# A change to a kernel

A Trainium2 kernel in raw Bass. Each change is traced through the code before it is run; then its result is given, and at the end why.

## The inputs

From the reference program:

~~~python
kernel_name = 'mk_perceiver_d1_seqx_r4_3c84a5'
~~~

The reference program's inputs, by name, type and shape:

~~~text
x: float32 [1, 128, 256]
ctx_1024: float32 [1, 12544, 256]
L0_xattn_Wq: float32 [256, 256]
L0_xattn_bq: float32 [256]
L0_xattn_Wk: float32 [256, 256]
L0_xattn_bk: float32 [256]
L0_xattn_Wv: float32 [256, 256]
L0_xattn_bv: float32 [256]
L0_xattn_Wo: float32 [256, 256]
L0_xattn_bo: float32 [256]
L0_attn_wg_w: float32 [256, 256]
L0_attn_wg_b: float32 [256]
L0_attn_wq_w: float32 [256, 256]
L0_attn_wq_b: float32 [256]
L0_attn_wk_w: float32 [256, 256]
L0_attn_wk_b: float32 [256]
L0_attn_wv_w: float32 [256, 256]
L0_attn_wv_b: float32 [256]
L0_attn_out_w: float32 [256, 256]
L0_attn_out_b: float32 [256]
L0_ffn_attn_norm_w: float32 [256]
L0_ffn_ffn_norm_w: float32 [256]
L0_ffn_wq: float32 [256, 256]
L0_ffn_wk: float32 [256, 256]
L0_ffn_wv: float32 [256, 256]
L0_ffn_wo: float32 [256, 256]
L0_ffn_router_w: float32 [256, 8]
L0_ffn_w1: float32 [8, 256, 512]
L0_ffn_w3: float32 [8, 256, 512]
L0_ffn_w2: float32 [8, 512, 256]
L0_ffn_freqs_cis: float32 [512, 16]
~~~

## The kernel

This version passes the check below. Parts that the changes do not touch are left out, as marked.

~~~python
from contextlib import ExitStack
import concourse.bass as bass
from concourse import mybir
F32 = mybir.dt.float32
F32R = mybir.dt.float32r
I32 = mybir.dt.int32
ALU = mybir.AluOpType
ACT = mybir.ActivationFunctionType
AX_X = mybir.AxisListType.X
P = 128
D = 256
DC = D // P
H = 16
HD = D // H
VW = HD + 1
PAIRS = H // 2
KEYS = 12544
BLOCKS = 7
CHUNKS = KEYS // P // BLOCKS
STEPS = CHUNKS // 2
HALF = CHUNKS // 2
GROUPS = 4
GH = H // GROUPS
EXPERTS = 8
INNER = 512
IC = INNER // P
SCALE = 0.25
MASKED = -4.0e9
EPS_LN, EPS_RMS, EPS_Z = 1e-5, 1e-6, 1e-6
WEIGHTS = ["xq", "xk", "xv", "xo", "aq", "ak", "av", "ag", "ao", "fq", "fk", "fv", "fo"]
BIASES = ["bxq", "bxk", "bxv", "bxo", "baq", "bak", "bav", "bag", "bao", "anw", "fnw"]
C_ID, C_BM, C_CA, C_HM, C_MM, C_LT = 0, 128, 256, 384, 392, 408
C_N = C_LT + EXPERTS * EXPERTS
COUNTING = [
    "ch_ready",
    "cl_ready",
    "kv_done",
    "kvf_ready",
    "kh_ready",
    "kl_ready",
    "val_ready",
    "kt_done",
    "kt_ready",
    "mx_done",
    "mx_read",
    "curmax_ready",
    "mparts_ready",
    "mt_done",
    "qmat_ready",
    "bmax_ready",
    "sc_done",
    "exp_ready",
    "pv_done",
    "part_ready",
]
ONCE = [
    "pool_setup", "dve_ident", "dve_pvzero", "act_wkvh", "dve_wkvl",
    "dve_xn", "pe_xnT", "dve_xnT", "pe_q", "dve_qparts", "pe_qT", "dve_qmat", "act_qmat",
    "dve_dmax", "act_bw", "pe_partT", "dve_partT_read",
    "dve_att", "pe_attT", "dve_attT", "pe_xo",
    "dve_a_xn", "pe_a_xnT", "dve_a_xnT", "pe_a_proj", "dve_a_neg", "act_a_exp", "dve_a_qkv",
    "pe_a_qT", "pe_a_kv", "dve_a_kvr", "pe_a_num", "dve_a_out", "pe_a_outT", "dve_a_outT", "pe_a_o",
# ... lines 63 to 69 left out
LOADS = ["ld_x", "ld_const", "ld_q", "ld_kv", "ld_ctx0", "ld_ctx1", "ld_small", "ld_experts0",
         "ld_experts1", "ld_experts2", "ld_experts3", "experts_loaded", "stored"]
def perceiver_layer(nc, dr, out):
    ctx = ExitStack()
    with ctx:
        def sb(name, shape, dt=F32):
            return ctx.enter_context(nc.sbuf_tensor(name, shape, dt))
        S = {n: ctx.enter_context(nc.semaphore(n)) for n in COUNTING + ONCE + LOADS + ["dve_chain"]}
        x = sb("x_in", [P, D])
        w = {n: sb("w_" + n, [P, DC, D]) for n in WEIGHTS}
        router = sb("router", [P, DC, EXPERTS])
        bias = sb("bias", [P, len(BIASES), D])
        const = sb("const", [P, C_N])
        freqs = sb("freqs", [P, HD])
        ident_r = sb("ident_r", [P, P], F32R)
        ones = sb("ones", [P, 1])
        parts = sb("parts", [P, BLOCKS, GROUPS * P])
        bmax = sb("bmax", [P, BLOCKS, H])
        small = sb("small", [P, 512])
        xn = sb("xn", [P, D])
        xnT = sb("xnT", [P, DC, P])
        ARENA = 142 * 1024
        at = [(nc.sbuf_base + 31) // 32 * 32]
        arena_end = at[0] + ARENA
        sb("arena", [P, ARENA // 4])
        arena_start = at[0]
        def place(name, shape, dt=F32):
            size = 4
            for n in shape[1:]:
                size *= n
            h = nc.alloc_sbuf_tensor_at(name, shape, dt, offset=at[0])
            at[0] += (size + 31) // 32 * 32
            assert at[0] <= arena_end, (name, at[0] - arena_end)
            return h
        kT = place("kT", [P, STEPS, PAIRS, 2 * P], F32R)
        ctxT = place("ctxT", [P, CHUNKS, DC, P])
        kparts = [place(f"kparts{i}", [P, PAIRS, P], F32R) for i in range(2)]
# ... lines 107 to 110 left out
        kbias = place("kbias", [P, 2, D])
        probs = [place(f"probs{i}", [P, GH, P]) for i in range(GROUPS)]
        qmat = place("qmat", [P, H, P], F32R)
        qparts = place("qparts", [P, H, 96], F32R)
        stepmax = place("stepmax", [P, STEPS, H])
        curmax = place("curmax", [P, H])
        maxparts = place("maxparts", [P, P], F32R)
        at[0] = arena_start
        w3 = place("w3", [P, EXPERTS, DC, INNER])
# ... lines 120 to 126 left out
        kbd = place("kbd", [P, DC, H // DC, P])
        oT = place("oT", [P, GROUPS, P])
        vaug = place("vaug", [P, H, VW])
        kvr = place("kvr", [P, DC, P + H // DC])
# ... lines 131 to 133 left out
        B = [ctx.enter_context(nc.psum_tensor(f"bank{i}", [P, 512], F32)) for i in range(8)]
        kv_bank, kt_bank, mx_bank, sc_bank, pv_bank = B[0], B[1], B[2:4], B[4:7], B[7]
        ident = const[:, C_ID:C_ID + P]
        def kv_of(j):
            return sc_bank[2] if j % CHUNKS == 1 else kv_bank
        def bv(first, n=1):
            i = BIASES.index(first)
            return bias[:, i:i + n, :]
        def per_head(v, n):
            return v.unsqueeze(2).broadcast_to([v.shape[0], v.shape[1], n])
        def over_heads(v, n):
            return v.unsqueeze(1).broadcast_to([v.shape[0], n, v.shape[1]])
        block = ctx.enter_context(nc.Block())
        @block.sync
        def _(sp):
            def ctx_load(b, half):
                if not isinstance(b, int) or b > 0:
                    sp.wait_ge(S["cl_ready"], b * CHUNKS - CHUNKS + HALF * (half + 1))
                sp.dma_start(ctxT[:, HALF * half:HALF * (half + 1), :, :],
                             dr["ctxT"][b, half]).then_inc(S[f"ld_ctx{half}"], 16)
            def weight(name):
                return w[name][:, :, :], dr["w_" + name].rearrange("(c p) n -> p c n", p=P)
            sp.dma_start(x[:, :], dr["x"]).then_inc(S["ld_x"], 16)
            sp.dma_start(const[:, :], dr["const"]).then_inc(S["ld_const"], 16)
            sp.dma_start(*weight("xq")).then_inc(S["ld_q"], 16)
            for n, name in enumerate(BIASES):
                sp.dma_start(bias[:, n, :], dr[name].partition_broadcast(P)).then_inc(S["ld_q"], 16)
            sp.dma_start(*weight("xk")).then_inc(S["ld_kv"], 16)
            sp.dma_start(*weight("xv")).then_inc(S["ld_kv"], 16)
            ctx_load(0, 0)
            ctx_load(0, 1)
            for name in WEIGHTS[3:]:
                sp.dma_start(*weight(name)).then_inc(S["ld_small"], 16)
            sp.dma_start(router[:, :, :], dr["router"].rearrange("(c p) n -> p c n", p=P)).then_inc(S["ld_small"], 16)
            sp.dma_start(freqs[:, :], dr["freqs"][0:P, :]).then_inc(S["ld_small"], 16)
            with sp.Fori(1, BLOCKS, 1) as b:
                ctx_load(b, 0)
                ctx_load(b, 1)
            sp.wait_ge(S["pv_done"], BLOCKS * CHUNKS * GROUPS)
            sp.wait_ge(S["part_ready"], BLOCKS)
            for e in range(0, EXPERTS, 2):
                for big, name in ((w1, "w1"), (w3, "w3")):
                    for c in range(DC):
                        sp.dma_start(big[:, e:e + 2, c, :],
                                     dr[name][e:e + 2, c * P:(c + 1) * P, :].rearrange("e p n -> p e n")
                                     ).then_inc(S[f"ld_experts{e // 2}"], 16)
                for i in range(2):
                    sp.dma_start(w2[:, e + i, :, :], dr["w2"][e + i].rearrange("(c p) n -> p c n", p=P)
                                 ).then_inc(S[f"ld_experts{e // 2}"], 16)
            for m in range(EXPERTS // 2):
                sp.wait_ge(S[f"ld_experts{m}"], 16 * (2 * DC + 2))
                sp.sem_inc(S["experts_loaded"], 1)
            sp.wait_ge(S["dve_fin"], 1)
            sp.dma_start(out, fin[:, :]).then_inc(S["stored"], 16)
            sp.wait_ge(S["stored"], 16)
        @block.gpsimd
        def _(pool):
            pool.memset(ones[:, :], 1.0)
            pool.memset(val[:, :, :, HD:VW], 1.0)
            pool.memset(qparts[:, :, :].bitcast(F32), 0.0)
            pool.memset(maxparts[:, :].bitcast(F32), 0.0)
            for i in range(2):
                last = pool.memset(kparts[i][:, :, 96:P].bitcast(F32), 1.0)
            last.then_inc(S["pool_setup"], 1)
            pool.wait_ge(S["ld_q"], 16 * (1 + len(BIASES)))
            def context_low(b, j):
                n = b * CHUNKS + j
                pool.wait_ge(S["ch_ready"], n + 1)
                pool.tensor_tensor(cparts[j % 2][:, 1, :, :], ctxT[:, j % CHUNKS, :, :],
                                   cparts[j % 2][:, 0, :, :].bitcast(F32), ALU.subtract
                                   ).then_inc(S["cl_ready"], 1)
            def low_parts(n, i):
                pool.wait_ge(S["kh_ready"], n + 1)
                pool.tensor_tensor(
                    kparts[i][:, :, 32:64],
                    kvf[i][:, 0, :].rearrange("p (a c) -> p a c", c=32),
                    kparts[i][:, :, 0:32].bitcast(F32), ALU.subtract).then_inc(S["kl_ready"], 1)
            def values(b, j):
                if not isinstance(b, int) or b > 0:
                    pool.wait_ge(S["pv_done"], b * (CHUNKS * GROUPS) - (CHUNKS - j - 1) * GROUPS)
                pool.tensor_tensor(
                    val[:, j, :, 0:HD],
                    kvf[j % 2][:, 1, :].rearrange("p (h d) -> p h d", d=HD),
                    bv("bxv")[:, 0, :].rearrange("p (h d) -> p h d", d=HD), ALU.add).then_inc(S["val_ready"], 1)
            def steps(b, last):
                for s in range(STEPS):
                    if s > 0:
                        values(b, 2 * s - 1)
                    low_parts(b * CHUNKS + 2 * s + 1, 1)
                    if not (last and s == STEPS - 1):
                        context_low(b, 2 * s + 3)
                    values(b, 2 * s)
                    if not (last and s == STEPS - 1):
                        low_parts(b * CHUNKS + 2 * s + 2, 0)
                    if not (last and s >= STEPS - 2):
                        context_low(b, 2 * s + 4)
                values(b, CHUNKS - 1)
# ... lines 231 to 233 left out
            context_low(0, 2)
            steps(0, False)
            with pool.Fori(1, BLOCKS - 1, 1) as b:
                steps(b, False)
            steps(BLOCKS - 1, True)
        @block.scalar
        def _(act):
            def context_high(b, j):
                n = b * CHUNKS + j
                act.wait_ge(S[f"ld_ctx{j % CHUNKS // HALF}"], (b + j // CHUNKS) * 16 + 16)
                if not isinstance(b, int) or n >= 2:
                    act.wait_ge(S["kv_done"], n - 1)
                act.activation(cparts[j % 2][:, 0, :, :], ctxT[:, j % CHUNKS, :, :], ACT.Copy
                               ).then_inc(S["ch_ready"], 1)
            act.wait_ge(S["ld_kv"], 32)
            for i, name in enumerate(("xk", "xv")):
                last = act.activation(wkv[:, 0, :, i * D:(i + 1) * D], w[name][:, :, :], ACT.Copy)
            last.then_inc(S["act_wkvh"], 1)
            context_high(0, 0)
            context_high(0, 1)
            act.wait_ge(S["pe_qT"], GROUPS)
            for g in (1, 3):
                act.activation(qmat[0:96, GH * g:GH * (g + 1), :],
                               B[2 + g][0:96, :].rearrange("p (h q) -> p h q", q=P), ACT.Copy
                               ).then_inc(S["act_qmat"], 1)
            def high_parts(n, i):
                act.wait_ge(S["kvf_ready"], n + 1)
                if not isinstance(n, int) or n >= 2:
                    act.wait_ge(S["kt_done"], 2 * n - 2)
                for seg in (0, 2):
                    last = act.activation(kparts[i][:, :, 32 * seg:32 * seg + 32],
                                          kvf[i][:, 0, :].rearrange("p (a c) -> p a c", c=32), ACT.Copy)
                last.then_inc(S["kh_ready"], 1)
            def exponentials(c, k):
                for k in (k, k + 1):
                    n = c * (CHUNKS * GROUPS) + k
                    act.wait_ge(S["sc_done"], n + 1)
                    if k >= GROUPS:
                        act.wait_ge(S["pv_done"], n - (GROUPS - 1))
                    act.activation(probs[k % GROUPS][:, :, :],
                                   sc_bank[k % 3][:, :].rearrange("p (h q) -> p h q", q=P), ACT.Exp
                                   ).then_inc(S["exp_ready"], 1)
            def steps(b, first, last):
                for s in range(STEPS):
                    if not first:
                        exponentials(b - 1, 8 * s)
                        exponentials(b - 1, 8 * s + 2)
                    high_parts(b * CHUNKS + 2 * s + 1, 1)
                    if not (last and s == STEPS - 1):
                        context_high(b, 2 * s + 3)
                    if not first:
                        exponentials(b - 1, 8 * s + 4)
                        exponentials(b - 1, 8 * s + 6)
                    if not (last and s == STEPS - 1):
                        high_parts(b * CHUNKS + 2 * s + 2, 0)
                    if not (last and s >= STEPS - 2):
                        context_high(b, 2 * s + 4)
            act.wait_ge(S["pool_setup"], 1)
            high_parts(0, 0)
            context_high(0, 2)
            steps(0, True, False)
            with act.Fori(1, BLOCKS - 1, 1) as b:
                steps(b, False, False)
            steps(BLOCKS - 1, False, True)
            for k in range(0, CHUNKS * GROUPS, 2):
                exponentials(BLOCKS - 1, k)
            act.wait_ge(S["dve_dmax"], 1)
            act.activation(bmax[:, :, :], bmax[:, :, :], ACT.Exp).then_inc(S["act_bw"], 1)
            act.wait_ge(S["dve_a_neg"], 1)
            act.activation(tc[:, :], tc[:, :], ACT.Exp)
            act.activation(tb[:, D:2 * D], tb[:, D:2 * D], ACT.Exp, scale=-1.0).then_inc(S["act_a_exp"], 1)
            for g in range(GROUPS):
                act.wait_ge(S["dve_c_sub"], g + 1)
                act.activation(sm[:, GH * g:GH * (g + 1), :], sm[:, GH * g:GH * (g + 1), :], ACT.Exp,
                               scale=SCALE).then_inc(S["act_c_exp"], 1)
            for g in (1, 3):
                act.wait_ge(S["pe_c_pT"], g + 1)
                act.activation(pT[:, GH * g:GH * (g + 1), :],
                               B[g][:, :].rearrange("p (h q) -> p h q", q=P), ACT.Copy).then_inc(S["act_c_pT"], 1)
            act.wait_ge(S["dve_m_sub"], 1)
            act.activation(small[:, 8:16], small[:, 8:16], ACT.Exp).then_inc(S["act_m_exp"], 1)
            def expert(e, i):
                act.wait_ge(S["pe_m_h"], e + 1)
                if not isinstance(e, int) or e >= 2:
                    act.wait_ge(S["dve_m_g"], e - 1)
                act.activation(sig[i], B[i][:, :], ACT.Sigmoid).then_inc(S["act_m_sig"], 1)
                act.wait_ge(S["pe_m_gT"], e + 1)
                if not isinstance(e, int) or e >= 2:
                    act.wait_ge(S["pe_m_down"], e - 1)
                act.activation(gT[i], B[4 + i][:, :], ACT.Copy).then_inc(S["act_m_gT"], 1)
            sig = [sm[:, 4 * i:4 * i + 4, :].rearrange("p a b -> p (a b)") for i in range(2)]
            gT = [pT[:, 4 * i:4 * i + 4, :].rearrange("p a b -> p (a b)") for i in range(2)]
# ... lines 326 to 331 left out
        def _(pe):
            def transpose_d(src, bank, done):
                for c in range(DC):
                    last = pe.transpose(bank[:, c * P:(c + 1) * P], src[:, c * P:(c + 1) * P], ident)
                last.then_inc(S[done], 1)
            def project(srcT, names, bank):
                for i, name in enumerate(names):
                    for c in range(DC):
                        last = pe.matmul(bank[:, i * D:(i + 1) * D], srcT[:, c, :], w[name][:, c, :],
                                         start=(c == 0), stop=(c == DC - 1))
                return last
# ... lines 343 to 346 left out
            pe.wait_ge(S["ld_q"], 16 * (1 + len(BIASES)))
            project(xnT, ["xq"], B[1]).then_inc(S["pe_q"], 1)
            pe.wait_ge(S["dve_qparts"], 1)
            pe.wait_ge(S["dve_ident"], 1)
            pe.wait_ge(S["pool_setup"], 1)
            for g in range(GROUPS):
                for h in range(GH):
                    last = pe.transpose(B[2 + g][0:96, h * P:(h + 1) * P].bitcast(F32R), qparts[:, GH * g + h, :],
                                        ident_r[:, :])
                last.then_inc(S["pe_qT"], 1)
            def keys_values(b, j, some=None):
                n = b * CHUNKS + j
                products = [(a, v, c) for a, v in ((0, 0), (1, 0), (0, 1)) for c in range(DC)]
                if some != 1:
                    pe.wait_ge(S["cl_ready"], n + 1)
                    if j % CHUNKS == 2:
                        pe.wait_ge(S["kvf_ready"], n - 1)
                    elif j != 1 and j != CHUNKS + 1 and j > 0:
                        pe.wait_ge(S["kvf_ready"], n)
                bank = kv_of(j)
                for i, (a, v, c) in enumerate(products):
                    if some is None or i // (len(products) // 2) == some:
                        last = pe.matmul(bank[:, :], cparts[j % 2][:, a, c, :], wkv[:, v, c, :],
                                         start=(i == 0), stop=(i == len(products) - 1))
                if some != 0:
                    last.then_inc(S["kv_done"], 1)
            def turn_keys(b, j, u):
                n = b * CHUNKS + j
                if u == 0:
                    pe.wait_ge(S["kl_ready"], n + 1)
                if u == 1 or not isinstance(b, int) or n > 0:
                    pe.wait_ge(S["kt_ready"], 2 * n + u)
                for p in range(PAIRS // 2):
                    last = pe.transpose(kt_bank[:, p * P:(p + 1) * P].bitcast(F32R),
                                        kparts[j % 2][:, u * (PAIRS // 2) + p, :], ident_r[:, :])
                last.then_inc(S["kt_done"], 1)
            def max_scores(b, s, v):
                m = b * (8 * STEPS) + (8 * s + v)
                pe.wait_ge(S["kt_ready"], b * (2 * CHUNKS) + 4 * s + (3 if v < 4 else 4))
                if not isinstance(b, int) or m >= 2:
                    pe.wait_ge(S["mx_read"], m - 1)
                for a in range(2):
                    last = pe.matmul(mx_bank[v % 2][:, a * 2 * P:(a + 1) * 2 * P], qmat[0:96, 2 * v + a, :],
                                     kT[0:96, s, v, :], start=True, stop=True)
                last.then_inc(S["mx_done"], 1)
            def turn_max(b):
                pe.wait_ge(S["mparts_ready"], b * 2 + 2)
                pe.transpose(mx_bank[0][:, 0:P].bitcast(F32R), maxparts[:, :], ident_r[:, :]).then_inc(S["mt_done"], 1)
            def scores(c, k):
                for k in (k, k + 1):
                    n, g = c * (CHUNKS * GROUPS) + k, k % GROUPS
                    if k < GROUPS:
                        pe.wait_ge(S["qmat_ready"], c * GROUPS + (g + 1))
                    if k >= 3:
                        pe.wait_ge(S["exp_ready"], n - 2)
                    j = k // GROUPS
                    for i in range(2):
                        p = 2 * g + i
                        last = pe.matmul(sc_bank[k % 3][:, i * 2 * P:(i + 1) * 2 * P],
                                         kT[:, j // 2, p, (j % 2) * P:(j % 2 + 1) * P],
                                         qmat[:, 2 * p:2 * p + 2, :], start=True, stop=True)
                    last.then_inc(S["sc_done"], 1)
            def weighted_values(c, k):
                for k in (k, k + 1):
                    j, g = k // GROUPS, k % GROUPS
                    pe.wait_ge(S["exp_ready"], c * (CHUNKS * GROUPS) + k + 1)
                    if g == 0:
                        pe.wait_ge(S["val_ready"], c * CHUNKS + (j + 1))
                    for r in range(GH):
                        last = pe.matmul(pv_bank[32 * r:32 * r + VW, g * P:(g + 1) * P], val[:, j, GH * g + r, :],
                                         probs[g][:, r, :], start=(k == 0), stop=(j == CHUNKS - 1),
                                         skip_group_check=True)
                    last.then_inc(S["pv_done"], 1)
            def quarter(b, s, i, first, last):
                k = 8 * s + 2 * i
                if not first:
                    scores(b - 1, k)
                    if k > 0:
                        weighted_values(b - 1, k - 2)
                turn_keys(b, 2 * s + i // 2, i % 2)
                ms, v = (s, 2 * i - 4) if i >= 2 else (s - 1, 2 * i + 4)
                if ms >= 0 and i != 2:
                    max_scores(b, ms, v)
                if i == 0 and s > 0:
                    keys_values(b, 2 * s + 1)
                if i == 2 and s > 0 and not (last and s == STEPS - 1):
                    keys_values(b, 2 * s + 2)
                if ms >= 0 and i == 2:
                    max_scores(b, ms, v)
                if ms >= 0:
                    max_scores(b, ms, v + 1)
            def steps(b, first, last):
                for s in range(STEPS):
                    for i in range(4):
                        quarter(b, s, i, first, last)
                if not last:
                    keys_values(b, CHUNKS + 1, 0)
                max_scores(b, STEPS - 1, 4)
                if not last:
                    keys_values(b, CHUNKS + 1, 1)
                max_scores(b, STEPS - 1, 5)
                if not first:
                    weighted_values(b - 1, 8 * STEPS - 2)
                max_scores(b, STEPS - 1, 6)
                max_scores(b, STEPS - 1, 7)
                if not last:
                    keys_values(b, CHUNKS + 2)
                turn_max(b)
            pe.wait_ge(S["dve_wkvl"], 2)
            pe.wait_ge(S["dve_pvzero"], 1)
            pe.wait_ge(S["dve_qmat"], 2)
            pe.wait_ge(S["act_qmat"], 2)
            for j in range(3):
                keys_values(0, j)
            steps(0, True, False)
            with pe.Fori(1, BLOCKS - 1, 1) as b:
                steps(b, False, False)
            steps(BLOCKS - 1, False, True)
            for k in range(0, 8 * STEPS, 2):
                scores(BLOCKS - 1, k)
                if k > 0:
                    weighted_values(BLOCKS - 1, k - 2)
            weighted_values(BLOCKS - 1, 8 * STEPS - 2)
            pe.wait_ge(S["part_ready"], BLOCKS)
            for b in range(BLOCKS):
                if b >= 2:
                    pe.wait_ge(S["dve_partT_read"], b - 1)
                for g in range(GROUPS):
                    last = pe.transpose(B[5 + b % 2][:, g * P:(g + 1) * P], parts[:, b, g * P:(g + 1) * P], ident)
                last.then_inc(S["pe_partT"], 1)
            pe.wait_ge(S["dve_att"], 1)
            transpose_d(xn, B[0], "pe_attT")
            pe.wait_ge(S["dve_attT"], 1)
            pe.wait_ge(S["ld_small"], 16 * (len(WEIGHTS) - 3 + 2))
            project(xnT, ["xo"], B[1]).then_inc(S["pe_xo"], 1)
            pe.wait_ge(S["dve_a_xn"], 1)
            transpose_d(xn, B[0], "pe_a_xnT")
            pe.wait_ge(S["dve_a_xnT"], 1)
            project(xnT, ["aq", "ak"], B[1]).then_inc(S["pe_a_proj"], 1)
            project(xnT, ["av", "ag"], B[2]).then_inc(S["pe_a_proj"], 1)
            pe.wait_ge(S["dve_a_qkv"], 1)
            transpose_d(ta, B[3], "pe_a_qT")
            for c in range(DC):
                pe.matmul(B[4][:, c * D:c * D + P], ta[:, D + c * P:D + (c + 1) * P], tb[:, c * P:(c + 1) * P],
                          start=True, stop=True)
                last = pe.matmul(B[4][:, c * D + P:c * D + P + 1], ta[:, D + c * P:D + (c + 1) * P], ones[:, :],
                                 start=True, stop=True)
            last.then_inc(S["pe_a_kv"], 1)
            pe.wait_ge(S["dve_a_kvr"], 1)
            for c in range(DC):
                last = pe.matmul(B[5][:, c * D:c * D + P + H // DC], xnT[:, c, :], kvr[:, c, :], start=True, stop=True)
            last.then_inc(S["pe_a_num"], 1)
            pe.wait_ge(S["dve_a_out"], 1)
            transpose_d(xn, B[0], "pe_a_outT")
            pe.wait_ge(S["dve_a_outT"], 1)
            project(xnT, ["ao"], B[1]).then_inc(S["pe_a_o"], 1)
            pe.wait_ge(S["dve_c_xn"], 1)
            transpose_d(xn, B[0], "pe_c_xnT")
            pe.wait_ge(S["dve_c_xnT"], 1)
            project(xnT, ["fq", "fk"], B[1]).then_inc(S["pe_c_proj"], 1)
            project(xnT, ["fv"], B[2]).then_inc(S["pe_c_proj"], 1)
            pe.wait_ge(S["dve_c_qk"], 1)
            for c in range(2 * DC):
                last = pe.transpose(B[3][:, c * P:(c + 1) * P], ta[:, c * P:(c + 1) * P], ident)
            last.then_inc(S["pe_c_qkT"], 1)
            for c in range(DC):
                pe.wait_ge(S["dve_c_kbd"], c + 1)
                for u in range(2):
                    pe.matmul(B[4 + 2 * c + u][:, :], xnT[:, c, :], kbd[:, c, GH * u:GH * (u + 1), :],
                              start=True, stop=True).then_inc(S["pe_c_scores"], 1)
            for g in range(GROUPS):
                pe.wait_ge(S["act_c_exp"], g + 1)
                for h in range(GH):
                    last = pe.transpose(B[g][:, h * P:(h + 1) * P], sm[:, GH * g + h, :], ident)
                last.then_inc(S["pe_c_pT"], 1)
            pe.wait_ge(S["dve_c_pT"], 2)
# ... lines 523 to 534 left out
            pe.wait_ge(S["dve_c_attT"], 1)
            project(xnT, ["fo"], B[1]).then_inc(S["pe_c_proj_o"], 1)
            pe.wait_ge(S["dve_m_t"], 1)
            transpose_d(xn, B[0], "pe_m_tT")
# ... lines 539 to 542 left out
            def up(m, i):
                e = m * 2 + i
                pe.wait_ge(S["experts_loaded"], m + 1)
                if not isinstance(e, int) or e >= 2:
                    pe.wait_ge(S["dve_m_g"], e - 1)
                for bank, big in ((B[i], w1), (B[2 + i], w3)):
                    for c in range(DC):
                        last = pe.matmul(bank[:, :], xnT[:, c, :], big[:, e, c, :], start=(c == 0), stop=(c == DC - 1))
                last.then_inc(S["pe_m_h"], 1)
            def turn(e, i):
                pe.wait_ge(S["dve_m_g"], e + 1)
                if not isinstance(e, int) or e >= 2:
                    pe.wait_ge(S["act_m_gT"], e - 1)
                for k in range(IC):
                    last = pe.transpose(B[4 + i][:, k * P:(k + 1) * P], sm[:, 8 + 4 * i + k, :], ident)
                last.then_inc(S["pe_m_gT"], 1)
            def down(e, i, first, final):
                pe.wait_ge(S["act_m_gT"], e + 1)
                for k in range(IC):
                    last = pe.matmul(B[6][:, 0:D], pT[:, 4 * i + k, :], w2[:, e, k, :],
                                     start=(first and k == 0), stop=(final and k == IC - 1))
                last.then_inc(S["pe_m_down"], 1)
                if final:
                    return last
# ... lines 567 to 580 left out
        def _(dve):
            links = [0]
            def link(ins):
                links[0] += 1
                ins.then_inc(S["dve_chain"], 1)
                dve.wait_ge(S["dve_chain"], links[0])
            def rsqrt(v, y, tmp):
                link(dve.tensor_scalar(tmp.bitcast(I32), v.bitcast(I32), 1, None, ALU.logical_shift_right))
                link(dve.tensor_scalar(y.bitcast(I32), tmp.bitcast(I32), -1.0, float(0x5F3759DF), ALU.mult, ALU.add))
                for _ in range(3):
                    link(dve.scalar_tensor_tensor(tmp, y, y, v, ALU.mult, ALU.mult))
                    link(dve.tensor_scalar(tmp, tmp, -0.5, 1.5, ALU.mult, ALU.add))
                    link(dve.tensor_tensor(y, y, tmp, ALU.mult))
            def layernorm(dst, src):
                link(dve.bn_stats(small[:, 0:6], src))
                link(dve.bn_aggr(small[:, 6:8], small[:, 0:6]))
                link(dve.tensor_scalar(small[:, 7:8], small[:, 7:8], EPS_LN, None, ALU.add))
                rsqrt(small[:, 7:8], small[:, 8:9], small[:, 9:10])
                return dve.tensor_scalar(dst, src, small[:, 6:7], small[:, 8:9], ALU.subtract, ALU.mult)
            def rmsnorm(dst, src, weight, tmp):
                link(dve.tensor_tensor(tmp, src, src, ALU.mult))
                link(dve.tensor_reduce(small[:, 0:1], tmp, AX_X, ALU.add))
                link(dve.tensor_scalar(small[:, 1:2], small[:, 0:1], 1.0 / D, EPS_RMS, ALU.mult, ALU.add))
                rsqrt(small[:, 1:2], small[:, 2:3], small[:, 3:4])
                return dve.scalar_tensor_tensor(dst, src, small[:, 2:3], weight, ALU.mult, ALU.mult)
            def turned(dst, bank, pe_signal, signal):
                dve.wait_ge(S[pe_signal], 1)
                dve.tensor_copy(dst[:, :, :], bank[:, 0:D].rearrange("p (c n) -> p c n", n=P)).then_inc(S[signal], 1)
# ... lines 609 to 611 left out
            dve.wait_ge(S["ld_const"], 16)
            dve.tensor_copy(ident_r[:, :], ident).then_inc(S["dve_ident"], 1)
            turned(xnT, B[0], "pe_xnT", "dve_xnT")
            dve.wait_ge(S["ld_q"], 16 * (1 + len(BIASES)))
# ... lines 616 to 623 left out
            for seg in (0, 32):
                for a in range(2):
                    last = dve.tensor_scalar(qp4[:, :, a, seg + HD * a:seg + HD * (a + 1)], q4[:, :, a, :],
                                             SCALE, None, ALU.mult)
            link(last)
            for a in range(2):
# ... lines 630 to 632 left out
            for g in (0, 2):
                dve.wait_ge(S["pe_qT"], g + 1)
                dve.tensor_copy(qmat[0:96, GH * g:GH * (g + 1), :],
                                B[2 + g][0:96, :].rearrange("p (h q) -> p h q", q=P)).then_inc(S["dve_qmat"], 1)
            dve.wait_ge(S["act_qmat"], 2)
            dve.memset(pv_bank[:, :], 0.0).then_inc(S["dve_pvzero"], 1)
            dve.wait_ge(S["act_wkvh"], 1)
            for i, name in enumerate(("xk", "xv")):
                dve.tensor_tensor(wkv[:, 1, :, i * D:(i + 1) * D], w[name][:, :, :],
                                  wkv[:, 0, :, i * D:(i + 1) * D].bitcast(F32), ALU.subtract
                                  ).then_inc(S["dve_wkvl"], 1)
            def kv_out(b, j):
                n, i = b * CHUNKS + j, j % 2
                dve.wait_ge(S["kv_done"], n + 1)
                if not isinstance(n, int) or n >= 2:
                    dve.wait_ge(S["val_ready"], n - 1)
                    dve.wait_ge(S["kl_ready"], n - 1)
                dve.tensor_tensor(kvf[i][:, :, :], kv_of(j)[:, :].rearrange("p (s n) -> p s n", s=2),
                                  kbias[:, :, :], ALU.add).then_inc(S["kvf_ready"], 1)
            def keys_out(b, j, u):
                dve.wait_ge(S["kt_done"], b * (2 * CHUNKS) + (2 * j + u + 1))
                dve.tensor_copy(kT[:, j // 2, 4 * u:4 * u + 4, (j % 2) * P:(j % 2 + 1) * P],
                                kt_bank[:, :].rearrange("p (a k) -> p a k", k=P)).then_inc(S["kt_ready"], 1)
            def step_max(b, s, v):
                dve.wait_ge(S["mx_done"], b * (8 * STEPS) + (8 * s + v + 1))
                dve.tensor_reduce(stepmax[:, s, 2 * v:2 * v + 2],
                                  mx_bank[v % 2][:, :].rearrange("p (a k) -> p a k", a=2), AX_X, ALU.max
                                  ).then_inc(S["mx_read"], 1)
            def block_max(b):
                dve.wait_ge(S["mx_read"], b * (8 * STEPS) + 8 * STEPS)
                dve.tensor_reduce(curmax[:, :], stepmax[:, :, :].rearrange("p s h -> p h s"), AX_X, ALU.max
                                  ).then_inc(S["curmax_ready"], 1)
                dve.wait_ge(S["curmax_ready"], b + 1)
                dve.tensor_scalar(maxparts[:, 96:96 + H], curmax[:, :], -1.0, None, ALU.mult
                                  ).then_inc(S["mparts_ready"], 1)
                dve.wait_ge(S["mparts_ready"], b * 2 + 1)
                dve.scalar_tensor_tensor(maxparts[:, 96 + H:P], curmax[:, :], -1.0,
                                         maxparts[:, 96:96 + H].bitcast(F32), ALU.mult, ALU.subtract
                                         ).then_inc(S["mparts_ready"], 1)
                dve.tensor_scalar(bmax[:, b, :], curmax[:, :], 1.0, None, ALU.mult).then_inc(S["bmax_ready"], 1)
            def max_rows(b, g):
                if g == 0:
                    dve.wait_ge(S["mt_done"], b + 1)
                dve.tensor_tensor(qmat[96:P, GH * g:GH * (g + 1), :],
                                  over_heads(mx_bank[0][96:P, 0:P], GH),
                                  per_head(const[96:P, C_MM + GH * g:C_MM + GH * (g + 1)], P), ALU.mult
                                  ).then_inc(S["qmat_ready"], 1)
            def part_out(c):
                dve.wait_ge(S["pv_done"], c * (CHUNKS * GROUPS) + CHUNKS * GROUPS)
                dve.tensor_scalar(parts[:, c, :], pv_bank[:, :], 1.0, None, ALU.mult).then_inc(S["part_ready"], 1)
            def quarter(b, s, i, last):
                keys_out(b, 2 * s + i // 2, i % 2)
                ms, v = (s, 2 * i - 4) if i >= 2 else (s - 1, 2 * i + 4)
                if ms >= 0 and i != 2:
                    step_max(b, ms, v)
                if i == 0 and s > 0:
                    kv_out(b, 2 * s + 1)
                if i == 2 and not (last and s == STEPS - 1):
                    kv_out(b, 2 * s + 2)
                if ms >= 0 and i == 2:
                    step_max(b, ms, v)
                if ms >= 0:
                    step_max(b, ms, v + 1)
            def steps(b, first, last):
                for s in range(STEPS):
                    for i in range(4):
                        quarter(b, s, i, last)
                for v in range(4, 8):
                    step_max(b, STEPS - 1, v)
                block_max(b)
                max_rows(b, 0)
                max_rows(b, 1)
                if not last:
                    kv_out(b, CHUNKS + 1)
                if not first:
                    part_out(b - 1)
                max_rows(b, 2)
                max_rows(b, 3)
            kv_out(0, 0)
            kv_out(0, 1)
            steps(0, True, False)
            with dve.Fori(1, BLOCKS - 1, 1) as b:
                steps(b, False, False)
            steps(BLOCKS - 1, False, True)
            part_out(BLOCKS - 1)
            dve.wait_ge(S["bmax_ready"], BLOCKS)
            link(dve.tensor_reduce(small[:, 16:32], bmax[:, :, :].rearrange("p b h -> p h b"), AX_X, ALU.max))
            dve.tensor_tensor(bmax[:, :, :], bmax[:, :, :], over_heads(small[:, 16:32], BLOCKS), ALU.subtract
                              ).then_inc(S["dve_dmax"], 1)
            dve.wait_ge(S["act_bw"], 1)
            merged = ta[:, 0:H * VW].rearrange("p (h v) -> p h v", v=VW)
            piece = tb[:, 0:H * VW].rearrange("p (h v) -> p h v", v=VW)
            for b in range(BLOCKS):
                dve.wait_ge(S["pe_partT"], b + 1)
                bank = B[5 + b % 2][:, :].rearrange("p (h v) -> p h v", v=32)[:, :, 0:VW]
                ins = dve.tensor_tensor(merged if b == 0 else piece, bank, per_head(bmax[:, b, :], VW), ALU.mult)
                ins.then_inc(S["dve_partT_read"], 1)
                dve.wait_ge(S["dve_partT_read"], b + 1)
# ... lines 731 to 742 left out
            link(dve.tensor_tensor(ta[:, :].rearrange("p (s n) -> p s n", s=2),
                                   B[1][:, :].rearrange("p (s n) -> p s n", s=2), bv("baq", 2), ALU.add))
            dve.tensor_scalar(tc[:, :], ta[:, :], 0.0, None, ALU.min)
            dve.wait_ge(S["pe_a_proj"], 2)
            dve.tensor_tensor(tb[:, :].rearrange("p (s n) -> p s n", s=2),
                              B[2][:, :].rearrange("p (s n) -> p s n", s=2), bv("bav", 2), ALU.add
                              ).then_inc(S["dve_a_neg"], 1)
            dve.wait_ge(S["act_a_exp"], 1)
            dve.scalar_tensor_tensor(ta[:, :], ta[:, :], 0.0, tc[:, :], ALU.max, ALU.add).then_inc(S["dve_a_qkv"], 1)
            link(dve.tensor_scalar(tb[:, D:2 * D], tb[:, D:2 * D], 1.0, None, ALU.add))
            dve.reciprocal(tc[:, 0:D], tb[:, D:2 * D])
            dve.wait_ge(S["pe_a_qT"], 1)
            dve.tensor_copy(xnT[:, :, :], B[3][:, 0:D].rearrange("p (c n) -> p c n", n=P))
            dve.wait_ge(S["pe_a_kv"], 1)
            for c in range(DC):
                dve.tensor_tensor(kvr[:, c, 0:P], B[4][:, c * D:c * D + P], const[:, C_BM:C_BM + P], ALU.mult)
                last = dve.tensor_scalar(kvr[:, c, P:P + H // DC], const[:, C_HM:C_HM + H // DC],
                                         B[4][:, c * D + P:c * D + P + 1], None, ALU.mult)
            last.then_inc(S["dve_a_kvr"], 1)
            dve.wait_ge(S["pe_a_num"], 1)
# ... lines 763 to 797 left out
            for c in range(DC):
                dve.tensor_tensor(kbd[:, c, :, :], over_heads(B[3][:, D + c * P:D + (c + 1) * P], H // DC),
                                  per_head(const[:, C_HM:C_HM + H // DC], P), ALU.mult).then_inc(S["dve_c_kbd"], 1)
            for g in range(GROUPS):
                s4 = sm[:, GH * g:GH * (g + 1), :]
# ... lines 803 to 826 left out
            E = EXPERTS
# ... lines 828 to 847 left out
            def gated(e, i):
                sig = sm[:, 4 * i:4 * i + 4, :].rearrange("p a b -> p (a b)")
                g = sm[:, 8 + 4 * i:12 + 4 * i, :].rearrange("p a b -> p (a b)")
                dve.wait_ge(S["act_m_sig"], e + 1)
                if not isinstance(e, int) or e >= 2:
                    dve.wait_ge(S["pe_m_gT"], e - 1)
                dve.tensor_tensor(sig, sig, B[i][:, :], ALU.mult).then_inc(S["dve_m_w"], 1)
                dve.wait_ge(S["dve_m_w"], e + 1)
                dve.scalar_tensor_tensor(g, sig, share[:, e, :], B[2 + i][:, :], ALU.mult, ALU.mult
                                         ).then_inc(S["dve_m_g"], 1)
# ... lines 858 to 864 left out
MATRICES = {"w_xq": ("L0_xattn_Wq", True), "w_xk": ("L0_xattn_Wk", True), "w_xv": ("L0_xattn_Wv", True),
# ... lines 866 to 870 left out
VECTORS = {"bxq": "L0_xattn_bq", "bxk": "L0_xattn_bk", "bxv": "L0_xattn_bv", "bxo": "L0_xattn_bo",
           "baq": "L0_attn_wq_b", "bak": "L0_attn_wk_b", "bav": "L0_attn_wv_b", "bag": "L0_attn_wg_b",
           "bao": "L0_attn_out_b", "anw": "L0_ffn_attn_norm_w", "fnw": "L0_ffn_ffn_norm_w"}
def constants(np):
    c = np.zeros((P, C_N), np.float32)
    i = np.arange(P)
    c[:, C_ID:C_ID + P] = np.eye(P)
    c[:, C_BM:C_BM + P] = i[:, None] // HD == i[None, :] // HD
    c[:, C_CA:C_CA + P] = np.where(i[:, None] >= i[None, :], 0.0, MASKED)
    c[:, C_HM:C_HM + P // HD] = i[:, None] // HD == np.arange(P // HD)[None, :]
    c[96:, C_MM:C_MM + H] = np.arange(32)[:, None] % H == np.arange(H)[None, :]
    e = np.arange(EXPERTS)
    c[:, C_LT:] = (e[None, :] < e[:, None]).reshape(1, -1)
    return c
def kernel(**inputs):
# ... lines 886 to 898 left out
    dr = {n: nc.dram_tensor(f"in_{n}", a.shape, mybir.dt.from_np(a.dtype), kind="ExternalInput").ap()
          for n, a in arrays.items()}
    out = nc.dram_tensor("out", (P, D), F32, kind="ExternalOutput").ap()
# ... lines 902 to 905 left out
~~~

## The check

Each version is built for the chip and then run in the instruction-level simulator with its race detector on. The run must end, and the outputs must be finite and agree with the reference within bounds. A version can fail by a data race, a semaphore race, a deadlock, NaN or inf, wrong values, a read of memory that it has not written, or a refusal by the build. The simulator fills memory that was never written with NaN and refuses most reads of bytes that still belong to an earlier tile.

## Change 1, to the kernel above

~~~diff
--- before.py
+++ after.py
@@ -47,6 +47,7 @@
     "mparts_ready",
     "mt_done",
     "qmat_ready",
+    "qmat1_ready",
     "bmax_ready",
     "sc_done",
     "exp_ready",
@@ -83,7 +84,7 @@
         freqs = sb("freqs", [P, HD])
         ident_r = sb("ident_r", [P, P], F32R)
         ones = sb("ones", [P, 1])
-        parts = sb("parts", [P, BLOCKS, GROUPS * P])
+        parts = sb("parts", [P, BLOCKS + 1, GROUPS * P])
         bmax = sb("bmax", [P, BLOCKS, H])
         small = sb("small", [P, 512])
         xn = sb("xn", [P, D])
@@ -170,7 +171,7 @@
                 ctx_load(b, 0)
                 ctx_load(b, 1)
             sp.wait_ge(S["pv_done"], BLOCKS * CHUNKS * GROUPS)
-            sp.wait_ge(S["part_ready"], BLOCKS)
+            sp.wait_ge(S["part_ready"], BLOCKS + 1)
             for e in range(0, EXPERTS, 2):
                 for big, name in ((w1, "w1"), (w3, "w3")):
                     for c in range(DC):
@@ -264,8 +265,19 @@
                     last = act.activation(kparts[i][:, :, 32 * seg:32 * seg + 32],
                                           kvf[i][:, 0, :].rearrange("p (a c) -> p a c", c=32), ACT.Copy)
                 last.then_inc(S["kh_ready"], 1)
-            def exponentials(c, k):
+            def max_rows(b):
+                for h in range(GH, 2 * GH):
+                    if h == GH:
+                        act.wait_ge(S["mt_done"], b * 2 + 2)
+                    last = act.activation(qmat[96:P, h, :], mx_bank[1][96:P, 0:P], ACT.Copy,
+                                          scale=const[96:P, C_MM + h:C_MM + h + 1])
+                last.then_inc(S["qmat1_ready"], 1)
+            def part_out(c):
+                act.activation(parts[:, c, :], pv_bank[:, :], ACT.Copy).then_inc(S["part_ready"], 1)
+            def exponentials(c, k, part=None):
                 for k in (k, k + 1):
+                    if k == 1 and part is not None:
+                        part_out(part)
                     n = c * (CHUNKS * GROUPS) + k
                     act.wait_ge(S["sc_done"], n + 1)
                     if k >= GROUPS:
@@ -276,9 +288,12 @@
             def steps(b, first, last):
                 for s in range(STEPS):
                     if not first:
-                        exponentials(b - 1, 8 * s)
+                        exponentials(b - 1, 8 * s, b - 1 if s == 0 else None)
+                        if s > 0:
+                            exponentials(b - 1, 8 * s + 2)
+                    high_parts(b * CHUNKS + 2 * s + 1, 1)
+                    if not first and s == 0:
                         exponentials(b - 1, 8 * s + 2)
-                    high_parts(b * CHUNKS + 2 * s + 1, 1)
                     if not (last and s == STEPS - 1):
                         context_high(b, 2 * s + 3)
                     if not first:
@@ -288,6 +303,7 @@
                         high_parts(b * CHUNKS + 2 * s + 2, 0)
                     if not (last and s >= STEPS - 2):
                         context_high(b, 2 * s + 4)
+                max_rows(b)
             act.wait_ge(S["pool_setup"], 1)
             high_parts(0, 0)
             context_high(0, 2)
@@ -296,7 +312,9 @@
                 steps(b, False, False)
             steps(BLOCKS - 1, False, True)
             for k in range(0, CHUNKS * GROUPS, 2):
-                exponentials(BLOCKS - 1, k)
+                exponentials(BLOCKS - 1, k, BLOCKS - 1 if k == 0 else None)
+            act.wait_ge(S["pv_done"], BLOCKS * CHUNKS * GROUPS)
+            part_out(BLOCKS)
             act.wait_ge(S["dve_dmax"], 1)
             act.activation(bmax[:, :, :], bmax[:, :, :], ACT.Exp).then_inc(S["act_bw"], 1)
             act.wait_ge(S["dve_a_neg"], 1)
@@ -391,14 +409,20 @@
                 last.then_inc(S["mx_done"], 1)
             def turn_max(b):
                 pe.wait_ge(S["mparts_ready"], b * 2 + 2)
-                pe.transpose(mx_bank[0][:, 0:P].bitcast(F32R), maxparts[:, :], ident_r[:, :]).then_inc(S["mt_done"], 1)
-            def scores(c, k):
+                for i in range(2):
+                    pe.transpose(mx_bank[i][:, 0:P].bitcast(F32R), maxparts[:, :], ident_r[:, :]
+                                 ).then_inc(S["mt_done"], 1)
+            def scores(c, k, kv=True):
                 for k in (k, k + 1):
                     n, g = c * (CHUNKS * GROUPS) + k, k % GROUPS
-                    if k < GROUPS:
-                        pe.wait_ge(S["qmat_ready"], c * GROUPS + (g + 1))
+                    if k == 1:
+                        pe.wait_ge(S["qmat1_ready"], c + 1)
+                    elif k < GROUPS:
+                        pe.wait_ge(S["qmat_ready"], c * (GROUPS - 1) + max(1, g))
                     if k >= 3:
                         pe.wait_ge(S["exp_ready"], n - 2)
+                    elif k == 2 and kv:
+                        pe.wait_ge(S["kvf_ready"], c * CHUNKS + CHUNKS + 2)
                     j = k // GROUPS
                     for i in range(2):
                         p = 2 * g + i
@@ -409,6 +433,8 @@
             def weighted_values(c, k):
                 for k in (k, k + 1):
                     j, g = k // GROUPS, k % GROUPS
+                    if k == 0:
+                        pe.wait_ge(S["part_ready"], c + 1)
                     pe.wait_ge(S["exp_ready"], c * (CHUNKS * GROUPS) + k + 1)
                     if g == 0:
                         pe.wait_ge(S["val_ready"], c * CHUNKS + (j + 1))
@@ -429,10 +455,13 @@
                     max_scores(b, ms, v)
                 if i == 0 and s > 0:
                     keys_values(b, 2 * s + 1)
-                if i == 2 and s > 0 and not (last and s == STEPS - 1):
-                    keys_values(b, 2 * s + 2)
-                if ms >= 0 and i == 2:
+                if i == 2:
+                    project = s > 0 and not (last and s == STEPS - 1)
+                    if project:
+                        keys_values(b, 2 * s + 2, 0)
                     max_scores(b, ms, v)
+                    if project:
+                        keys_values(b, 2 * s + 2, 1)
                 if ms >= 0:
                     max_scores(b, ms, v + 1)
             def steps(b, first, last):
@@ -463,16 +492,16 @@
                 steps(b, False, False)
             steps(BLOCKS - 1, False, True)
             for k in range(0, 8 * STEPS, 2):
-                scores(BLOCKS - 1, k)
+                scores(BLOCKS - 1, k, False)
                 if k > 0:
                     weighted_values(BLOCKS - 1, k - 2)
             weighted_values(BLOCKS - 1, 8 * STEPS - 2)
-            pe.wait_ge(S["part_ready"], BLOCKS)
+            pe.wait_ge(S["part_ready"], BLOCKS + 1)
             for b in range(BLOCKS):
                 if b >= 2:
                     pe.wait_ge(S["dve_partT_read"], b - 1)
                 for g in range(GROUPS):
-                    last = pe.transpose(B[5 + b % 2][:, g * P:(g + 1) * P], parts[:, b, g * P:(g + 1) * P], ident)
+                    last = pe.transpose(B[5 + b % 2][:, g * P:(g + 1) * P], parts[:, b + 1, g * P:(g + 1) * P], ident)
                 last.then_inc(S["pe_partT"], 1)
             pe.wait_ge(S["dve_att"], 1)
             transpose_d(xn, B[0], "pe_attT")
@@ -672,14 +701,11 @@
                 dve.tensor_scalar(bmax[:, b, :], curmax[:, :], 1.0, None, ALU.mult).then_inc(S["bmax_ready"], 1)
             def max_rows(b, g):
                 if g == 0:
-                    dve.wait_ge(S["mt_done"], b + 1)
+                    dve.wait_ge(S["mt_done"], b * 2 + 1)
                 dve.tensor_tensor(qmat[96:P, GH * g:GH * (g + 1), :],
                                   over_heads(mx_bank[0][96:P, 0:P], GH),
                                   per_head(const[96:P, C_MM + GH * g:C_MM + GH * (g + 1)], P), ALU.mult
                                   ).then_inc(S["qmat_ready"], 1)
-            def part_out(c):
-                dve.wait_ge(S["pv_done"], c * (CHUNKS * GROUPS) + CHUNKS * GROUPS)
-                dve.tensor_scalar(parts[:, c, :], pv_bank[:, :], 1.0, None, ALU.mult).then_inc(S["part_ready"], 1)
             def quarter(b, s, i, last):
                 keys_out(b, 2 * s + i // 2, i % 2)
                 ms, v = (s, 2 * i - 4) if i >= 2 else (s - 1, 2 * i + 4)
@@ -687,10 +713,10 @@
                     step_max(b, ms, v)
                 if i == 0 and s > 0:
                     kv_out(b, 2 * s + 1)
-                if i == 2 and not (last and s == STEPS - 1):
-                    kv_out(b, 2 * s + 2)
-                if ms >= 0 and i == 2:
+                if i == 2:
                     step_max(b, ms, v)
+                    if not (last and s == STEPS - 1):
+                        kv_out(b, 2 * s + 2)
                 if ms >= 0:
                     step_max(b, ms, v + 1)
             def steps(b, first, last):
@@ -700,21 +726,16 @@
                 for v in range(4, 8):
                     step_max(b, STEPS - 1, v)
                 block_max(b)
-                max_rows(b, 0)
-                max_rows(b, 1)
+                for g in (0, 2, 3):
+                    max_rows(b, g)
                 if not last:
                     kv_out(b, CHUNKS + 1)
-                if not first:
-                    part_out(b - 1)
-                max_rows(b, 2)
-                max_rows(b, 3)
             kv_out(0, 0)
             kv_out(0, 1)
             steps(0, True, False)
             with dve.Fori(1, BLOCKS - 1, 1) as b:
                 steps(b, False, False)
             steps(BLOCKS - 1, False, True)
-            part_out(BLOCKS - 1)
             dve.wait_ge(S["bmax_ready"], BLOCKS)
             link(dve.tensor_reduce(small[:, 16:32], bmax[:, :, :].rearrange("p b h -> p h b"), AX_X, ALU.max))
             dve.tensor_tensor(bmax[:, :, :], bmax[:, :, :], over_heads(small[:, 16:32], BLOCKS), ALU.subtract
~~~

### Trace

1. Hunks in order.
 - New semaphore `qmat1_ready`.
 - `parts` grows from 7 to 8 slots.
 - SP's `part_ready` wait rises from 7 to 8.
 - ACT gains `max_rows` (reads `mx_bank[1]` = B[3], writes `qmat[96:P, 4..7]`) and `part_out` (reads B[7], writes `parts[:, c]`).
 - ACT's `exponentials` takes `part`; at s = 0 `high_parts` moves before exponentials 2 and 3; `max_rows(b)` ends each ACT block. The tail adds `part_out(BLOCKS)`.
 - PE's `turn_max` transposes into B[2] and B[3], two `mt_done` per block.
 - `scores` waits on `qmat1_ready`, on 3 `qmat_ready` per block, and on `kvf_ready` at k = 2.
 - `weighted_values` waits on `part_ready` at k = 0.
 - `keys_values` at i = 2 is split around `max_scores`. The final transposes read `parts[:, b + 1]`.
 - DVE loses `part_out` and `max_rows(b, 1)`, swaps `step_max` with `kv_out` at i = 2, and puts `kv_out(b, CHUNKS + 1)` after its rows.

2. Constants: CHUNKS = 12544/128/7 = 14, STEPS = 7, GH = 4, 56 score groups per block. Space in bytes per partition: x 1024, weights 13 × 2048 = 26624, router 64, bias 11264, const 472 × 4 = 1888, freqs 64, ident_r 512, ones 32, parts 8 × 2048 = 16384, bmax 448, small 2048, xn 1024, xnT 1024, arena 145408. The sum is 207808. The Trainium skill's SBUF page gives about 208 KiB usable, 212992, so about 5 KiB remain, alignment aside. It fits.

3. Does `part_out(c)`, which carries no wait of its own, read B[7] before the previous block's products are in? It runs at k == 1, after the k = 0 pass executed `act.wait_ge(S["sc_done"], n + 1)`, n = 56c. On PE, `weighted_values(b - 1, 54)` stands at the end of `steps`, before the next block's `scores(b - 1, 0)`. The skill's TensorE page states that matmuls start and complete in program order, so `sc_done` ≥ 56c + 1 implies that all pv matmuls of block c - 1 landed. For c = 0 the bank holds the DVE zeros: PE waited on `dve_pvzero` before any of this. Ordered.

4. The opposite direction: can PE overwrite B[7] while ACT reads it? `weighted_values` at k = 0 waits `part_ready` ≥ c + 1. Part c is the (c+1)th increment: c = 0 gives 1, c = 3 gives 4, c = 6 gives 7. Only ACT increments it. The tail waits `pv_done` ≥ 392 and makes the eighth. Slots: `parts[0]` gets zeros, `parts[c]` gets block c - 1, `parts[7]` gets block 6; PE reads `b + 1` = 1..7 after `part_ready` ≥ 8. Indices agree and every slot read is written.

5. Does that wait deadlock? At block entry PE issues scores 0 and 1, turns keys, then issues scores 2, 3 and only then `weighted_values(c, 0)`. ACT needs only score 0 for the first exponential and then copies. Score 3 needs `exp_ready` 56c + 1, produced before the copy. No cycle. In the tail loop scores 0, 1, 2, 3 likewise precede the first weighted values.

6. Head 4..7 rows: `range(GH, 2 * GH)` with column `C_MM + h`. The old code used the same columns for g = 1. ACT reads `mx_bank[1][96:P, 0:P]` in PSUM, writes SBUF, and its scale is a 32-partition column starting at 96; the ScalarE page allows per-partition pointer scales, and an F32R destination is already used by ACT on `qmat`. Was `const` loaded from ACT's view? ACT waits `mt_done`; PE had waited `dve_ident`, which DVE raised after `ld_const`. Yes.

7. `mt_done` counts: bank 0 brings 2b + 1, bank 1 brings 2b + 2; DVE waits `b * 2 + 1`, ACT `b * 2 + 2`. For b = 6 these are 13 and 14. Is B[3] free at the second transpose? PE waits `mparts_ready` 2b + 2, which follows DVE's wait for `mx_read` = 56b + 56, so v = 7 has been read. DVE on B[2] and ACT on B[3] are different banks.

8. Can the next block's `max_scores` overwrite B[2] or B[3] early? In block b + 1 the first is quarter 2 of s = 0. Before it PE passed scores 1 (`qmat1_ready` ≥ b + 1) and scores 3 (`qmat_ready` ≥ 3b + 3). Both readers are finished. ACT's writes to `qmat` follow `mt_done`, hence follow all of the previous block's score matmuls.

9. `qmat_ready`: three increments for g = 0, 2, 3. Waits are 3c + 1 at k = 0, 3c + 2 at k = 2, 3c + 3 at k = 3; for c = 6: 19, 20, 21. k = 1 reads heads 4..7, covered by `qmat1_ready`. Complete.

10. B[6] doubles as the bank for chunk 1 of the next block, and DVE's read of it moved after its rows. Does score k = 2 overwrite it? The new wait is `kvf_ready` ≥ 14c + 16. `kv_out(c, 15)` has n = 14c + 15 and raises exactly that. For c = 5 it is 86, produced in `steps(5)`. For c = 6 there is no such chunk, and `kv=False` skips it; B[6]'s last reader, exponential 53 of block 5, was awaited by `weighted_values(5, 54)`. The DVE read cannot stall for ever: `val_ready` ≥ 14c + 14 needs `pv_done` ≥ 56c, already reached by PE before `turn_max`.

11. `maxparts`: DVE now waits for only the first transpose, while the second still reads it. The next write is in `block_max(b + 1)`, after DVE waited for later `mx_done` counts of in-order PE. Closed.

12. ACT order at s = 0: `high_parts(14b + 1)` needs `kvf_ready` 14b + 2 and `kt_done` 28b, both from the previous block's end. Exponentials 2, 3 then need scores 2, 3, which wait on the same `kvf_ready`. ACT's `max_rows(b)` stands after `context_high(b, 16)`, which PE needs for `keys_values(b, CHUNKS + 2)` before `turn_max`. No circle.

13. The split projection: 6 products, 3 per half, start at i = 0, stop at 5, on `kv_bank`, with `max_scores` in B[2] between them. The intervening group is in another bank, so no bits are cleared. `max_scores(b, s, 0)` waits `mx_read` 56b + 8s - 1, met in quarter 1. DVE's `step_max` then `kv_out` matches PE's order; at s = 0 `kv_out(b, 2)` reads a product made earlier, and its `val_ready` 14b + 1 depends on pv group 3, issued earlier in quarter 2.

14. Removed DVE `part_out` also used to order the arena reuse. SP now waits `pv_done` 392 and `part_ready` 8; DVE's last arena accesses precede `qmat_ready` 21, which PE waited for. DVE writes `ta` only after `pe_partT`. The lines 731 to 742 are left out and unaffected as far as shown.

15. No fault was found. The riskiest new access is ACT's waitless read of B[7]; it is closed by `act.wait_ge(S["sc_done"], n + 1)` before it and `pe.wait_ge(S["part_ready"], c + 1)` behind it. Residual doubt lies in the Copy with a pointer scale. The forecast is a pass.

Verdict before the run: it passes the check (chance of passing: 88 in 100).

### Result

The version passed the check.

## Why change 1 passed

A near version failed with a data race:

~~~text
PsumBankConflict: PSUM bank conflict (core 0): Activation READ(bank2) and the earlier DVE READ(bank2) both use PSUM bank 2, partitions 96-127, and nothing orders them: the earlier instruction is DVE instruction #138 and engine Activation is only synchronized with DVE instructions through #134.
Prior Instruction I-5480 : DVE TensorTensor out=[dt.float32r@qmat_64_set+198144:[[2048, 32], [1, 512]]] in=[dt.float32@bank2_set+49152:[[512, 32], [0, 4], [1, 128]], dt.float32@const_set+45716:[[472, 32], [1, 4], [0, 128]]] op=AluOpType.mult  update:S[qmat_ready]++1
[cut]
~~~

From that version to this one:

~~~diff
--- before.py
+++ after.py
@@ -269,6 +269,6 @@
                 for h in range(GH, 2 * GH):
                     if h == GH:
-                        act.wait_ge(S["mt_done"], b + 1)
-                    last = act.activation(qmat[96:P, h, :], mx_bank[0][96:P, 0:P], ACT.Copy,
+                        act.wait_ge(S["mt_done"], b * 2 + 2)
+                    last = act.activation(qmat[96:P, h, :], mx_bank[1][96:P, 0:P], ACT.Copy,
                                           scale=const[96:P, C_MM + h:C_MM + h + 1])
                 last.then_inc(S["qmat1_ready"], 1)
@@ -410,5 +410,7 @@
             def turn_max(b):
                 pe.wait_ge(S["mparts_ready"], b * 2 + 2)
-                pe.transpose(mx_bank[0][:, 0:P].bitcast(F32R), maxparts[:, :], ident_r[:, :]).then_inc(S["mt_done"], 1)
+                for i in range(2):
+                    pe.transpose(mx_bank[i][:, 0:P].bitcast(F32R), maxparts[:, :], ident_r[:, :]
+                                 ).then_inc(S["mt_done"], 1)
             def scores(c, k, kv=True):
                 for k in (k, k + 1):
@@ -700,5 +702,5 @@
             def max_rows(b, g):
                 if g == 0:
-                    dve.wait_ge(S["mt_done"], b + 1)
+                    dve.wait_ge(S["mt_done"], b * 2 + 1)
                 dve.tensor_tensor(qmat[96:P, GH * g:GH * (g + 1), :],
                                   over_heads(mx_bank[0][96:P, 0:P], GH),
~~~

The easiest place to break was the sharing of the turned maxima between two engines. ACT's new `max_rows` runs beside DVE's `max_rows(b, g)` for g = 0, 2, 3, and nothing orders those reads against each other. The deciding rule is on the Trainium skill's PSUM page: two different engines must not access one bank in one 32-partition quadrant at the same time, reads against reads included. The message applies the same rule.

In the near version both read `mx_bank[0][96:P, 0:P]`. The message reports ACT's read and DVE #138 on bank 2, partitions 96-127. The printed offsets identify the DVE side: 198144 - 96 × 2048 = 1536 is head 12, so it is the g = 3 row. ACT was synchronized with DVE only through #134, likely the second `maxparts` write, which `mparts_ready`, the transpose and `mt_done` pass on to ACT.

The passing version transposes twice, `for i in range(2)`, and ACT reads `mx_bank[1][96:P, 0:P]`. DVE waits `b * 2 + 1` and ACT `b * 2 + 2`. Before the second transpose PE waited for `mparts_ready`, which follows DVE's `mx_read` wait of 56b + 56, so bank 3 is free. The next block's `max_scores` comes after the `qmat1_ready` wait and the last `qmat_ready` wait. The pass and the conflict are simulator results; both are not run on a chip.

The trace in hindsight. The forecast was right. Step 7 decided it: "DVE on B[2] and ACT on B[3] are different banks", with counts 2b + 1 and 2b + 2. Step 8 closed the later overwrite. Step 15 ranked the waitless read of B[7] as riskiest; steps 3 and 4 close it soundly, while the near run failed at the shared bank.



The result settles, for the build and simulator, the doubt over Copy with a pointer scale and the fit of the eighth `parts` slot (207808 bytes by recount). Step 14 leans partly on left-out lines 731 to 742.

To carry over. When part of a PSUM read is moved to another engine, check whether any wait orders the two engines' reads of that bank and quadrant; if none does, add such a wait or give each its own bank, with completion counts matched to it.
